# A change to a kernel

A Trainium2 kernel in raw Bass. Each change is traced through the code before it is run; then its result is given, and at the end why.

## The inputs

From the reference program:

~~~python
kernel_name = 'mk_decoder_postln_d1_seqx_r4_33bc7c'
~~~

The reference program's inputs, by name, type and shape:

~~~text
x: float32 [16, 256, 256]
ctx_2048: float32 [16, 77, 512]
L0_attn_Wqkv: float32 [256, 768]
L0_attn_Wproj: float32 [256, 256]
L0_attn_bproj: float32 [256]
L0_xattn_w_qkv: float32 [768, 256]
L0_xattn_w_proj: float32 [256, 256]
L0_xattn_b_proj: float32 [256]
L0_ffn_router_w: float32 [8, 256]
L0_ffn_router_b: float32 [8]
L0_ffn_gate_w: float32 [8, 1024, 256]
L0_ffn_up_w: float32 [8, 1024, 256]
L0_ffn_down_w: float32 [8, 256, 1024]
~~~

## The kernel

This version passes the check below. Parts that the changes do not touch are left out, as marked.

~~~python
import concourse.bass as bass
from concourse import mybir
from contextlib import ExitStack
B, N, C, H, D = 16, 256, 256, 16, 16
NCTX = 77
BAND = 8
P = 128
TT = N // P
KT = C // P
WIN = P + BAND
W0 = [0, N - WIN]
NK = N + NCTX
EPS = 1e-5
SCALE = float(D) ** -0.5
NE, F = 8, 1024
FM = F // P
TM = 256
TMT = TM // P
WDQ = 4
MM = 2
MP = FM // MM
NTILE = (2 * B * N + NE * (TM - 1)) // TM
CAP = B * N + TM
SPARE = NE * CAP
NSLOT = SPARE + TM
LEVELS = (B * N + TM - 1) // TM
NTOK = B * N // P
UNITS, HU = 4, 4
PAIRS = UNITS // 2
MASKED = -1e30
PLANES = {"q": [(0, 3), (0, 2), (0, 1)], "k": [(0, 3), (1, 3), (2, 3)]}
ROWS = 6 * D
AHEAD = 8
GROUP = 4
ROUNDS = NTOK // GROUP
HALVES = 2
SIZES = [P, P, TT * WIN, NE, NE * LEVELS, NE * NE, NTILE * NE, NE, B * TT, TMT]
IDENT, UPPER, MASK, EXPERT, LEVEL, LOWER, TILE, REGION, TOKEN, NOWHERE, NCONST = [sum(SIZES[:i]) for i in range(11)]
CX = C + 4
AT_TOKEN, AT_EXPERT, AT_GATE, AT_MORE = range(C, CX)
class Step:
    def __init__(self, s, par, half, low, high):
        self.s, self.par, self.half, self.low, self.high = s, par, half, low, high
    def since(self, n):
        return self.low >= n
    def before(self, n):
        return self.high < n
def steps(eng, body, total=B, front=4, back=2, chain=None, per_pair=0, lanes=2):
# ... lines 49 to 55 left out
        for par in range(lanes):
# ... lines 57 to 61 left out
    for s in range(total - back, total):
        body(Step(s, s % lanes, s // lanes, s, s))
def alone(eng):
    eng.nop(nofuse=True)
class Chain:
    def __init__(self, eng, sem):
        self.eng, self.sem, self.at, self.inside = eng, sem, 0, None
    def mark(self, ins):
        self.at = self.at + 1
        if self.inside is not None:
            self.inside += 1
        ins.then_inc(self.sem, 1)
    def wait(self, apart=False):
        self.eng.wait_ge(self.sem, self.at)
        if apart:
            alone(self.eng)
    def link(self, ins, apart=False):
        self.mark(ins)
        self.wait(apart)
def kept_at(b, plane):
    return 2 - plane if b else plane
def project_first(nc, hbm, kept):
    fp32, bf16 = mybir.dt.float32, mybir.dt.bfloat16
    ALU = mybir.AluOpType
    ctx = ExitStack()
    with ctx:
        def sb(name, shape, dt=fp32):
            return ctx.enter_context(nc.sbuf_tensor(name, shape, dt))
        def sem(name):
            return ctx.enter_context(nc.semaphore(name))
# ... lines 92 to 99 left out
        ps = [[ctx.enter_context(nc.psum_tensor(f"a_ps{a}{b}", [P, 512], fp32)) for b in range(3)]
# ... lines 101 to 105 left out
        high_ready, res_ready, mid_ready = sem("a_high_ready"), sem("a_res_ready"), sem("a_mid_ready")
# ... lines 107 to 151 left out
        def _(pe):
            pe.wait_ge(weights_loaded, 16)
            def project(st):
                pe.wait_ge(x_loaded[st.par], st.half * 32 + 32)
                if st.since(2):
                    pe.wait_ge(res_ready, st.s * 3 - 3)
                    pe.wait_ge(v_ready, st.s - 1)
                for b, filled in ((0, q_filled), (1, k_filled)):
# ... lines 160 to 173 left out
        def _(act):
# ... lines 175 to 185 left out
            def split(st):
                if st.since(2):
                    act.wait_ge(stored[st.par], st.half * 64)
                act.wait_ge(x_loaded[st.par], st.half * 32 + 32)
                nc.scalar.copy(cplanes[:, st.par, kept_at(1, 0)], cT[:, st.par]).then_inc(high_ready, 1)
                for b, filled in ((0, q_filled), (1, k_filled)):
                    act.wait_ge(filled, st.s + 1)
                    nc.scalar.copy(planes[:, st.par, b, kept_at(b, 0)], ps[st.par][b][:]).then_inc(high_ready, 1)
                act.wait_ge(res_ready, st.s * 3 + 1)
                nc.scalar.copy(cplanes[:, st.par, kept_at(1, 1)], cres[:, st.par]).then_inc(mid_ready, 1)
                for b in range(2):
                    act.wait_ge(res_ready, st.s * 3 + (b + 2))
                    nc.scalar.copy(planes[:, st.par, b, kept_at(b, 1)], res[:, st.par, b]).then_inc(mid_ready, 1)
                act.wait_ge(v_filled, st.s + 1)
                nc.scalar.copy(vo[:, st.par, :, :, 0:D],
# ... lines 201 to 203 left out
        def _(dve):
            nc.vector.memset(vo[:, :, :, :, D:], 1.0).then_inc(ones_set, 1)
            def split(st):
                dve.wait_ge(high_ready, st.s * 3 + 1)
                nc.vector.tensor_tensor(cres[:, st.par], cT[:, st.par], cplanes[:, st.par, kept_at(1, 0)],
                                        ALU.subtract).then_inc(res_ready, 1)
                for b in range(2):
                    dve.wait_ge(high_ready, st.s * 3 + (b + 2))
                    nc.vector.tensor_tensor(res[:, st.par, b], ps[st.par][b][:],
                                            planes[:, st.par, b, kept_at(b, 0)], ALU.subtract).then_inc(res_ready, 1)
                dve.wait_ge(mid_ready, st.s * 3 + 1)
                nc.vector.tensor_tensor(cplanes[:, st.par, kept_at(1, 2)], cres[:, st.par],
# ... lines 216 to 224 left out
            nc.vector.tensor_copy(kept["trib"][:], const[:, UPPER:UPPER + P])
# ... lines 226 to 229 left out
        def _(pool):
            chain = Chain(pool, pool_seq)
            chain.link(nc.gpsimd.memset(kept["ks"][ROWS:ROWS + 3], 1.0))
            chain.link(nc.gpsimd.memset(kept["va"][:, :, :, :, D:], 1.0))
            chain.link(nc.gpsimd.memset(kept["onesb"][:], 1.0))
            chain.link(nc.gpsimd.memset(kept["eps"][:], EPS))
            chain.link(nc.gpsimd.memset(kept["count"][:], 0.0))
def load_qk(sp, hbm, kept, cross, s, par, half):
    hs = slice(half * H // HALVES, (half + 1) * H // HALVES)
    which, keys = ("2", NK) if cross else ("1", N)
    for name, dst, n in (("q", kept["qs"], N), ("k", kept["ks"], keys)):
        view, row = hbm[name + which].rearrange("s l (d h) t -> s (l d) h t", h=H), 0
        for lo, hi in PLANES[name]:
            sp.dma_start(dst[row:row + (hi - lo) * D, par, hs, 0:n],
                         view[bass.ds(s, 1), lo * D:hi * D, hs].rearrange("a p h t -> p (a h) t")
                         ).then_inc(kept["qk_loaded" + which][par][half], 16)
            row += (hi - lo) * D
def load_rest(sp, hbm, kept, cross, s, par):
    which = "2" if cross else "1"
    loaded, va = kept["rest_loaded" + which][par], kept["va"]
    sp.dma_start(va[:, par, 0:TT].rearrange("p t h d -> p t (h d)"),
                 hbm["v" + which][bass.ds(s, 1)].rearrange("a (t p) n -> p (a t) n", p=P)).then_inc(loaded, 16)
    sp.dma_start(kept["resid"][:, par], hbm["x1" if cross else "x"][bass.ds(s, 1)].rearrange(
        "a (t p) n -> p (a t) n", p=P)).then_inc(loaded, 16)
    if cross:
        sp.dma_start(va[0:NCTX, par, TT, :, 0:D], hbm["ctx"][bass.ds(s, 1), :, C:].rearrange(
            "a p (h d) -> p (a h) d", h=H)).then_inc(loaded, 16)
def attention(nc, hbm, kept, cross):
    fp32, bf16, i32, u32 = mybir.dt.float32, mybir.dt.bfloat16, mybir.dt.int32, mybir.dt.uint32
    ALU, ACT, AX = mybir.AluOpType, mybir.ActivationFunctionType, mybir.AxisListType
# ... lines 260 to 263 left out
    tiles = H * TT if cross else H
# ... lines 265 to 267 left out
    with ctx:
        def sb(name, shape, dt=fp32):
            return ctx.enter_context(nc.sbuf_tensor(u + name, shape, dt))
        def sem(name):
            return ctx.enter_context(nc.semaphore(u + name))
        def bank(name):
            return ctx.enter_context(nc.psum_tensor(u + name, [P, 512], fp32))
# ... lines 275 to 278 left out
        nm = sb("nm", [P, 2, H, TT])
        nmr = sb("nmr", [P, 2, TT, H])
        nmp = sb("nmp", [P, 2, TT, 3, H], bf16)
        nmT = sb("nmT", [3 * H, 2, N], bf16)
# ... lines 283 to 298 left out
        if cross:
# ... lines 300 to 305 left out
            hotb = sb("hotb", [P, TT, NE], bf16)
# ... lines 307 to 309 left out
            gate = sb("gate", [P, TT])
            place = sb("place", [P, TT, NE])
            pick = sb("pick", [P, TT * 2, NE])
            slotf = sb("slotf", [P, TT * 2])
            slot = sb("slot", [P, 2, TT * 2], u32)
            base = kept["count"]
        else:
            w = kept["wx"]
            res = sb("res", [P, 2, KT * N])
            planes = sb("planes", [P, 2, 3, KT * N], bf16)
            vo = sb("vo", [P, TT, H, 2 * D])
        st_bank = [bank(f"st{i}") for i in range(2)]
        tl_bank = bank("tl")
        sm_bank = [bank(f"sm{i}") for i in range(2)]
        pv_bank = bank("pv")
        m0, m1 = bank("m0"), bank("m1")
        mx_bank = m0 if cross else tl_bank
        ones_set = sem("ones_set")
        which = "2" if cross else "1"
        qk_loaded, rest_loaded = kept["qk_loaded" + which], kept["rest_loaded" + which]
        nm_loaded = [sem(f"nm_loaded{i}") for i in range(2)]
        sm_filled, sm_drained = sem("sm_filled"), sem("sm_drained")
        st_filled, st_drained = sem("st_filled"), sem("st_drained")
        tl_filled, tl_drained = sem("tl_filled"), sem("tl_drained")
        pv_filled, pv_drained, on_ready = sem("pv_filled"), sem("pv_drained"), sem("on_ready")
        nmp_ready, nm_filled, nm_drained = sem("nmp_ready"), sem("nm_filled"), sem("nm_drained")
        op_filled, resid_ready = sem("op_filled"), sem("resid_ready")
        stats_ready, rstd_ready, xn_ready = sem("stats_ready"), sem("rstd_ready"), sem("xn_ready")
# ... lines 338 to 350 left out
            v_drained, planes_ready = sem("v_drained"), sem("planes_ready")
            p_stored = sem("p_stored")
        block = ctx.enter_context(nc.Block())
        def tail(body, st, *args):
            if st.since(1):
                body(Step(st.s - 1, 1 - st.par, st.half - (1 - st.par), st.low - 1, st.high - 1), *args)
        def following_maximum(body, st, n):
            if n < tiles - ahead and st.before(B - 1):
                body(Step(st.s + 1, 1 - st.par, st.half + st.par, st.low + 1, st.high + 1), ahead + n)
            if tiles - ahead <= n < tiles and st.before(B - 2):
                body(Step(st.s + 2, st.par, st.half + 1, st.low + 2, st.high + 2), n - (tiles - ahead))
        @block.sync
        def _(sp):
            def load_maxima(st):
                sp.wait_ge(nm_drained, st.s + 1)
                for pl in range(3):
                    sp.dma_start(qs[ROWS + pl:ROWS + pl + 1, st.par], nmT[pl * H:pl * H + H, st.par]
                                 ).then_inc(nm_loaded[st.par], 16)
# ... lines 369 to 374 left out
            def store_x(st):
                sp.wait_ge(xn_ready, st.s + 1)
                sp.dma_start(x_out[bass.ds(st.s, 1)].rearrange("a (t p) n -> p (a t) n", p=P), xn[:, st.par, :, 0:C]
                             ).then_inc(x_stored[st.par], 16)
            def store_projected(st):
                sp.wait_ge(planes_ready, st.s * 2 + 2)
                for b, name in ((0, "q2"), (1, "k2")):
                    sp.dma_start(hbm[name][bass.ds(st.s, 1), :, :, 0:N].rearrange(
                        "a l (m p) t -> p (a l) m t", p=P), planes[:, b].rearrange(
                        "p l (m t) -> p l m t", m=KT)).then_inc(p_stored, 16)
                sp.wait_ge(v_drained, st.s + 1)
                alone(sp)
                sp.dma_start(hbm["v2"][bass.ds(st.s, 1)].rearrange("a (t p) n -> p (a t) n", p=P),
                             vo[:].rearrange("p t h d -> p t (h d)")).then_inc(p_stored, 16)
# ... lines 389 to 423 left out
            store_x(last)
            if not cross:
                store_projected(last)
                sp.wait_ge(p_stored, 48 * B)
            for par in range(2):
                sp.wait_ge(x_stored[par], 16 * B // 2)
        @block.tensor
        def _(pe):
            def maximum(st, n):
                h, t = (n // TT, n % TT) if cross else (n, 0)
                if h % (H // HALVES) == 0 and t == 0:
                    pe.wait_ge(qk_loaded[st.par][h // (H // HALVES)], (st.half + 1) * 6 * 16)
                if st.since(1) or n >= 2:
                    pe.wait_ge(sm_drained, st.s * tiles + (n - 1))
                out = sm_bank[n % 2]
                if cross:
                    last = nc.tensor.matmul(out[:, 0:NK], qs[0:ROWS, st.par, h, t * P:(t + 1) * P],
                                            ks[0:ROWS, st.par, h, 0:NK], start=True, stop=True)
                else:
                    nc.tensor.matmul(out[:, 0:TT * WIN], identb[:], maskb[:], start=True, stop=False,
                                     skip_group_check=True)
                    for t in range(TT):
                        last = nc.tensor.matmul(
                            out[:, t * WIN:(t + 1) * WIN], qs[0:ROWS, st.par, h, t * P:(t + 1) * P],
                            ks[0:ROWS, st.par, h, W0[t]:W0[t] + WIN], start=False, stop=(t == TT - 1),
                            skip_group_check=True)
                last.then_inc(sm_filled, 1)
            def scores(st, h):
# ... lines 452 to 469 left out
            def scores_context(st, pair):
                if st.since(1) or pair >= 1:
                    pe.wait_ge(tl_drained, st.s * (H // 2) + pair)
                for e in range(2):
                    last = nc.tensor.matmul(tl_bank[0:NCTX, e * N:(e + 1) * N],
                                            ks[:, st.par, pair * 2 + e, N:], qs[:, st.par, pair * 2 + e],
                                            start=True, stop=True)
                last.then_inc(tl_filled, 1)
            def weigh(st, g, c):
# ... lines 479 to 486 left out
                for j in range(HU):
                    kc = NCTX if c == TT else P
                    lhsT = va[0:kc, st.par, c, g * HU + j]
                    if c == TT:
                        cols, rhs = slice(0, N), pt[:, g % 2, j]
                    elif cross:
                        cols, rhs = slice(0, N), pm[:, g % 2, j, c * N:(c + 1) * N]
                    else:
                        cols, rhs = slice(W0[c], W0[c] + WIN), pm[:, g % 2, j, c * WIN:(c + 1) * WIN]
                    last = nc.tensor.matmul(pv_bank[32 * j:32 * j + 32, cols], lhsT, rhs, start=(c == 0),
                                            stop=(c == chunks - 1), skip_group_check=True)
                if c == chunks - 1:
                    last.then_inc(pv_filled, 1)
            def turn_maxima(st):
                pe.wait_ge(nmp_ready, st.s + 1)
                if cross and st.since(2):
                    pe.wait_ge(lg_drained, st.s - 1)
                if not cross and st.since(1):
                    pe.wait_ge(nm_drained, st.s)
                alone(pe)
                out = mx_bank[0:3 * H, 0:N // 2].bitcast(bf16)
                for t in range(TT):
                    last = nc.tensor.transpose(out[:, t * P:(t + 1) * P],
                                               nmp[:, st.par, t].rearrange("p l h -> p (l h)"), identb[:])
                last.then_inc(nm_filled, 1)
            def project(st, t, a):
                if a == 0:
                    if t == 0:
                        pe.wait_ge(resid_ready, st.s + 1)
                        if cross:
                            pe.wait_ge(nm_drained, st.s + 2 if st.before(B - 1) else B)
                        elif st.since(1):
                            pe.wait_ge(v_drained, st.s)
                    nc.tensor.matmul(m0[:, t * C:(t + 1) * C], ident, resid[:, st.par, t], start=True, stop=False)
                if t == 0:
                    pe.wait_ge(on_ready, st.s * PAIRS + (a + 1))
                last = nc.tensor.matmul(m0[:, t * C:(t + 1) * C], on[:, a, t * P:(t + 1) * P], wp[:, a],
                                        start=False, stop=(a == PAIRS - 1))
                if t == TT - 1 and a == PAIRS - 1:
                    last.then_inc(op_filled, 1)
            def turn_x(st):
                pe.wait_ge(xn_ready, st.s + 1)
                if st.since(1):
                    pe.wait_ge(rk_drained if cross else res_ready, st.s if cross else st.s * 2)
                for k in range(KT):
                    for t in range(TT):
                        last = nc.tensor.transpose(m1[:, k * N + t * P:k * N + (t + 1) * P],
                                                   xn[:, st.par, t, k * P:(k + 1) * P], ident)
                last.then_inc(tr_filled, 1)
            def project_part(b, out):
                for m in range(KT):
                    for k in range(KT):
                        last = nc.tensor.matmul(out[:, m * N:(m + 1) * N], w[:, k, b * C + m * P:b * C + (m + 1) * P],
                                                xnT[:, k], start=(k == 0), stop=(k == KT - 1))
                return last
            def project_q(st):
                pe.wait_ge(tr_drained, st.s + 1)
                project_part(0, m0).then_inc(q_filled, 1)
            def project_k(st):
                project_part(1, m1).then_inc(k_filled, 1)
            def project_v(st):
                pe.wait_ge(res_ready, st.s * 2 + 1)
                for t in range(TT):
                    for k in range(KT):
                        last = nc.tensor.matmul(m0[:, t * C:(t + 1) * C], xnT[:, k, t * P:(t + 1) * P],
                                                w[:, k, 2 * C:], start=(k == 0), stop=(k == KT - 1))
                last.then_inc(v_filled, 1)
            def logits(st):
                pe.wait_ge(tr_drained, st.s + 1)
                for t in range(TT):
                    for k in range(KT):
                        last = nc.tensor.matmul(m0[:, t * NE:(t + 1) * NE], xnT[:, k, t * P:(t + 1) * P], rw[:, k],
                                                start=(k == 0), stop=(k == KT - 1))
                last.then_inc(lg_filled, 1)
            def ranks(st):
                pe.wait_ge(hot_ready, st.s + 1)
                nc.tensor.matmul(m1[:, 0:NE], trib[:], hotb[:, 0], start=True, stop=True)
                nc.tensor.matmul(m1[:, NE:2 * NE], onesb[:], hotb[:, 0], start=True, stop=False)
                nc.tensor.matmul(m1[:, NE:2 * NE], trib[:], hotb[:, 1], start=False, stop=True)
                nc.tensor.matmul(m1[:, 2 * NE:3 * NE], onesb[:], hotb[:, 0], start=True, stop=False)
                nc.tensor.matmul(m1[:, 2 * NE:3 * NE], onesb[:], hotb[:, 1], start=False, stop=True
                                 ).then_inc(rk_filled, 1)
            first = Step(0, 0, 0, 0, 0)
            for n in range(tiles):
                maximum(first, n)
            turn_maxima(first)
            for n in range(ahead):
                maximum(Step(1, 1, 0, 1, 1), n)
            def step(st):
                nxt = Step(st.s + 1, 1 - st.par, st.half + st.par, st.low + 1, st.high + 1)
                n = 0
                def then(piece, *args):
                    piece(*args)
                    more_maxima()
                def weigh_between(st, g):
                    for c in range(chunks):
                        weigh(st, g, c)
                        if c < 2:
                            more_maxima()
                def more_maxima():
                    nonlocal n
                    following_maximum(maximum, st, n)
                    n += 1
                for pair in range(H // 2):
# ... lines 591 to 606 left out
                    if pair == 4:
                        then(tail, turn_x, st)
                        weigh_between(st, 1)
                        then(tail, logits if cross else project_q, st)
                    if pair == 5 and not cross:
                        tail(project_k, st)
                    if pair == 6 and not cross:
                        for c in range(chunks):
                            weigh(st, 2, c)
                if cross:
                    if st.before(B - 1):
                        turn_maxima(nxt)
                    tail(ranks, st)
                    weigh_between(st, 2)
                    weigh_between(st, 3)
                else:
                    tail(project_v, st)
                    for c in range(chunks):
                        weigh(st, 3, c)
            steps(pe, step)
            last = Step(B - 1, 1, B // 2 - 1, B - 1, B - 1)
            for t in range(TT):
                for a in range(PAIRS):
# ... lines 630 to 639 left out
        def _(act):
            chain = Chain(act, act_seq)
            nc.scalar.preload_act_table_set("natural_log_exp_and_others")
            def probabilities(st, pair):
# ... lines 644 to 650 left out
                                         scale=SCALE).then_inc(st_drained, 1)
                if cross:
                    act.wait_ge(tl_filled, st.s * (H // 2) + (pair + 1))
                    nc.scalar.activation(pt[:, g % 2, pair % 2 * 2:pair % 2 * 2 + 2], tl_bank[0:NCTX].rearrange(
                        "p (e t) -> p e t", e=2), ACT.Exp, scale=SCALE).then_inc(tl_drained, 1)
            def drain_maxima(st):
                act.wait_ge(nm_filled, st.s + 1)
                if st.since(2):
                    act.wait_ge(nm_loaded[st.par], st.half * 48)
                nc.scalar.copy(nmT[:, st.par], mx_bank[0:3 * H, 0:N // 2].bitcast(bf16)).then_inc(nm_drained, 1)
            def drain_x(st):
                act.wait_ge(tr_filled, st.s + 1)
                if st.since(1):
                    act.wait_ge(lg_filled if cross else v_filled, st.s)
                nc.scalar.copy(xnT[:].rearrange("p k t -> p (k t)"), m1[:]).then_inc(tr_drained, 1)
            def high_q(st):
                if st.since(1):
                    act.wait_ge(p_stored, st.s * 48)
                act.wait_ge(q_filled, st.s + 1)
                nc.scalar.copy(planes[:, 0, kept_at(0, 0)], m0[:]).then_inc(high_ready, 1)
            def high_k(st):
                act.wait_ge(k_filled, st.s + 1)
                nc.scalar.copy(planes[:, 1, kept_at(1, 0)], m1[:]).then_inc(high_ready, 1)
            def drain_v(st):
                if not st.since(1):
                    act.wait_ge(ones_set, 1)
                act.wait_ge(v_filled, st.s + 1)
                nc.scalar.copy(vo[:, :, :, 0:D], m0[:].rearrange("p (t h d) -> p t h d", t=TT, h=H)
                               ).then_inc(v_drained, 1)
            def gates(st):
                act.wait_ge(gap_ready, st.s + 1)
                nc.scalar.activation(egap[:], gap[:], ACT.Exp).then_inc(egap_ready, 1)
            def spread(st):
                act.wait_ge(stats_ready, st.s + 1)
                chain.link(nc.scalar.activation(lnv[:, st.par], mv[:, st.par, :, 1], ACT.Ln, bias=eps[:]))
                nc.scalar.activation(rstd[:, st.par], lnv[:, st.par], ACT.Exp, scale=-0.5).then_inc(rstd_ready, 1)
            def norm(st):
                act.wait_ge(shift_ready, st.s + 1)
                if st.since(2):
                    act.wait_ge(x_stored[st.par], st.half * 16)
                    if cross:
                        act.wait_ge(scattered[st.par], st.half * 64)
                for t in range(TT):
                    last = nc.scalar.activation(xn[:, st.par, t, 0:C], m0[:, t * C:(t + 1) * C], ACT.Identity,
                                                bias=shift[:, st.par, t:t + 1], scale=newton[:, st.par, t:t + 1])
                last.then_inc(xn_ready, 1)
# ... lines 697 to 728 left out
        def _(dve):
            chain = Chain(dve, dve_seq)
            if not cross:
                nc.vector.memset(vo[:, :, :, D:], 1.0).then_inc(ones_set, 1)
            def maximum(st, n):
                if n == 0 and st.since(2):
                    dve.wait_ge(nmp_ready, st.s - 1)
                dve.wait_ge(sm_filled, st.s * tiles + (n + 1))
                if cross:
                    nc.vector.reduce_max(nm[:, st.par, n // TT, n % TT:n % TT + 1], sm_bank[n % 2][:, 0:NK], AX.X,
                                         negate=True).then_inc(sm_drained, 1)
                else:
                    nc.vector.reduce_max(nm[:, st.par, n], sm_bank[n % 2][:, 0:TT * WIN].rearrange(
                        "p (t n) -> p t n", t=TT), AX.X, negate=True).then_inc(sm_drained, 1)
            def turn_out(st, g):
                dve.wait_ge(pv_filled, st.s * UNITS + (g + 1))
                nc.vector.transpose(turned[:, g % 2], pv_bank[:, 0:N]).then_inc(pv_drained, 1)
            def blocks(a):
                return a.rearrange("p (b r) -> p b r", r=32)
            def invert(st, g):
                dve.wait_ge(pv_drained, st.s * UNITS + (g + 1))
                chain.mark(nc.vector.reciprocal(rden[:, g % 2], blocks(turned[:, g % 2])[:, :, D:D + 1]))
            def divide(st, g):
                chain.wait()
                at = g % 2 * D
                chain.mark(nc.vector.tensor_tensor(blocks(joined[:])[:, :, at:at + D],
                                                   blocks(turned[:, g % 2])[:, :, 0:D], rden[:, g % 2].to_broadcast([P, N // 32, D]), ALU.mult))
            def turn_back(st, g):
                chain.wait(apart=True)
                if g == 1 and st.since(1):
                    dve.wait_ge(op_filled, st.s)
                    alone(dve)
                nc.vector.transpose(on[:, g // 2], joined[:]).then_inc(on_ready, 1)
            def statistics(st):
                dve.wait_ge(op_filled, st.s + 1)
                alone(dve)
                for t in range(TT):
                    last = nc.vector.bn_stats(stats[:, t], m0[:, t * C:(t + 1) * C])
                chain.mark(last)
            def collect(st):
                chain.wait(apart=True)
                for t in range(TT):
                    last = nc.vector.bn_aggr(mv[:, st.par, t], stats[:, t])
                last.then_inc(stats_ready, 1)
# ... lines 773 to 790 left out
            def residue(st, b, out):
                dve.wait_ge(high_ready, st.s * 2 + (b + 1))
                if st.since(1):
                    dve.wait_ge(planes_ready, st.s * 2)
                nc.vector.tensor_tensor(res[:, b], out[:], planes[:, b, kept_at(b, 0)], ALU.subtract
                                        ).then_inc(res_ready, 1)
            def residue_q(st):
                residue(st, 0, m0)
            def residue_k(st):
                residue(st, 1, m1)
            def choose(st, n):
                if n == 0:
                    dve.wait_ge(lg_filled, st.s + 1)
                    nc.vector.tensor_tensor(logit[:].rearrange("p t e -> p (t e)"), m0[:, 0:TT * NE],
                                            rb[:].rearrange("p t e -> p (t e)"), ALU.add).then_inc(lg_drained, 1)
                elif n == 1:
                    dve.wait_ge(lg_drained, st.s + 1)
                    alone(dve)
                    for t in range(TT):
                        last = nc.vector.max(top[:, t], logit[:, t])
                    chain.mark(last)
                elif n == 2:
                    chain.wait(apart=True)
                    for t in range(TT):
                        last = nc.vector.max_index(topi[:, t], top[:, t], logit[:, t])
# ... lines 816 to 825 left out
                else:
                    chain.wait()
                    hv = hot[:].rearrange("p (t k) e -> p t k e", t=TT)
                    nc.vector.tensor_tensor(hotb[:], hv[:, :, 0], hv[:, :, 1], ALU.add).then_inc(hot_ready, 1)
            def weights(st, n):
                if n == 0:
                    dve.wait_ge(egap_ready, st.s + 1)
                    chain.mark(nc.vector.tensor_scalar(oneg[:], egap[:], 1.0, None, ALU.add))
                elif n == 1:
                    chain.wait()
                    chain.mark(nc.vector.reciprocal(gate[:], oneg[:]))
                else:
                    chain.wait()
                    chain.link(nc.vector.tensor_tensor(xn[:, st.par, :, AT_GATE], egap[:], gate[:], ALU.mult))
                    nc.vector.tensor_tensor(xn[:, st.par, :, AT_MORE], gate[:], xn[:, st.par, :, AT_GATE], ALU.subtract)
                    nc.vector.tensor_copy(xn[:, st.par, :, AT_EXPERT], idxf[:, :, 0]).then_inc(gates_ready, 1)
            def assign(st, n):
                if n == 0:
                    dve.wait_ge(rk_filled, st.s + 1)
                    if st.since(1):
                        dve.wait_ge(rk_drained, st.s)
                    chain.mark(nc.vector.tensor_tensor(
                        place[:], m1[:, 0:TT * NE].rearrange("p (t e) -> p t e", t=TT),
                        base[:].unsqueeze(1).to_broadcast([P, TT, NE]), ALU.add))
                elif n == 1:
                    chain.wait()
                    nc.vector.tensor_tensor(base[:], m1[:, TT * NE:(TT + 1) * NE], base[:], ALU.add
                                            ).then_inc(rk_drained, 1)
                    chain.mark(nc.vector.tensor_tensor(
                        place[:], place[:], const[:, REGION:REGION + NE].unsqueeze(1).to_broadcast([P, TT, NE]),
                        ALU.add))
                elif n == 2:
                    chain.wait()
                    for t in range(TT):
                        last = nc.vector.tensor_tensor(pick[:, 2 * t:2 * t + 2], hot[:, 2 * t:2 * t + 2],
                                                       place[:, t:t + 1].to_broadcast([P, 2, NE]), ALU.mult)
                    chain.mark(last)
                elif n == 3:
                    chain.wait()
                    chain.mark(nc.vector.reduce_sum(slotf[:], pick[:], AX.X))
# ... lines 866 to 927 left out
        def _(pool):
            chain = Chain(pool, pool_seq)
            def split_maxima(st):
                pool.wait_ge(sm_drained, st.s * tiles + tiles)
                if st.since(2):
                    pool.wait_ge(nm_filled, st.s - 1)
                alone(pool)
                v = nm[:, st.par].rearrange("p h t -> p t h")
                chain.link(nc.gpsimd.tensor_copy(nmp[:, st.par, :, 0], v))
                chain.link(nc.gpsimd.tensor_tensor(nmr[:, st.par], v, nmp[:, st.par, :, 0], ALU.subtract), apart=True)
                chain.link(nc.gpsimd.tensor_copy(nmp[:, st.par, :, 1], nmr[:, st.par]))
                nc.gpsimd.tensor_tensor(nmp[:, st.par, :, 2], nmr[:, st.par], nmp[:, st.par, :, 1],
                                        ALU.subtract).then_inc(nmp_ready, 1)
            def low(st):
                for b in range(2):
                    pool.wait_ge(res_ready, st.s * 2 + (b + 1))
                    if st.since(1) and b == 0:
                        pool.wait_ge(p_stored, st.s * 48)
                    alone(pool)
                    chain.link(nc.gpsimd.tensor_copy(planes[:, b, kept_at(b, 1)], res[:, b]))
                    nc.gpsimd.tensor_tensor(planes[:, b, kept_at(b, 2)], res[:, b], planes[:, b, kept_at(b, 1)],
                                            ALU.subtract
                                            ).then_inc(planes_ready, 1)
# ... lines 951 to 964 left out
            def add_bias(st):
                pool.wait_ge(rest_loaded[st.par], (st.half + 1) * (3 if cross else 2) * 16)
                alone(pool)
                nc.gpsimd.tensor_tensor(resid[:, st.par], resid[:, st.par], bias[:], ALU.add).then_inc(resid_ready, 1)
            split_maxima(Step(0, 0, 0, 0, 0))
            def step(st):
                add_bias(st)
                if st.before(B - 1):
                    split_maxima(Step(st.s + 1, 1 - st.par, st.half + st.par, st.low + 1, st.high + 1))
                tail(scatter if cross else low, st)
# ... lines 975 to 982 left out
def experts(nc, hbm, kept):
    fp32, fp32r, i32, u32 = mybir.dt.float32, mybir.dt.float32r, mybir.dt.int32, mybir.dt.uint32
    ALU, ACT, AX = mybir.AluOpType, mybir.ActivationFunctionType, mybir.AxisListType
    ctx = ExitStack()
    with ctx:
        def sb(name, shape, dt=fp32):
            return ctx.enter_context(nc.sbuf_tensor("e_" + name, shape, dt))
        def sem(name):
            return ctx.enter_context(nc.semaphore("e_" + name))
        def bank(name):
            return ctx.enter_context(nc.psum_tensor("e_" + name, [P, 512], fp32))
# ... lines 994 to 1009 left out
        tiles = sb("tiles", [P, NE])
# ... lines 1011 to 1038 left out
        DM = FM // WDQ
        def slots(name, row):
            return hbm[name][bass.ds(row, TM)].rearrange("(t p) n -> p t n", p=P)
        def following(st):
            return Step(st.s + 1, 1 - st.par, st.half + st.par, st.low + 1, st.high + 1)
# ... lines 1044 to 1047 left out
            def pad(experts, padded):
                for e in experts:
                    row = sp.value_load(tail_of[0:1, e:e + 1], min_val=0, max_val=SPARE - TM)
                    sp.dma_start(slots("xs", row), zeros[:]).then_inc(padded, 16)
# ... lines 1052 to 1083 left out
            def turn(st):
                pe.wait_ge(xs_loaded[st.par], st.half * 16 + 16)
                for k in range(KT):
                    for t in range(TMT):
                        last = nc.tensor.transpose(t_bank[:, k * TM + t * P:k * TM + (t + 1) * P],
                                                   xs[:, st.par, t, k * P:(k + 1) * P], const[:, IDENT:IDENT + P])
                last.then_inc(x_filled, 1)
# ... lines 1091 to 1124 left out
        def _(act):
            def gu_part(st, g):
                if g == 0:
                    act.wait_ge(gu_loaded[st.par], st.half * 32 + 32)
                cut = slice(g * MM * P, (g + 1) * MM * P)
                nc.scalar.copy(gu_hi[:, :, :, cut], gu_raw[:, st.par, :, :, cut]).then_inc(gu_high, 1)
            def x_part(st):
                act.wait_ge(x_filled, st.s + 1)
                nc.scalar.copy(x_hi[:].rearrange("p k t -> p (k t)"), t_bank[:]).then_inc(x_high, 1)
            first = Step(0, 0, 0, 0, 0)
            for g in range(MP):
# ... lines 1136 to 1138 left out
            def tile(st):
                for g in range(MP):
# ... lines 1141 to 1148 left out
                    act.wait_ge(h_ready, st.s * MP + (g + 1))
                    nc.scalar.copy(h_hi[:, g * MM:(g + 1) * MM], h[:, g % 2]).then_inc(h_high, 1)
                if st.before(NTILE - 1):
                    x_part(following(st))
# ... lines 1153 to 1167 left out
            def table(at, *shape):
                n = 1
                for x in shape:
                    n *= x
                v = const[:, at:at + n]
                return v.rearrange("p (a b) -> p a b", b=shape[-1]) if len(shape) == 2 else v
# ... lines 1174 to 1194 left out
            def gu_part(st, g):
                dve.wait_ge(gu_high, st.s * MP + (g + 1))
                cut = slice(g * MM * P, (g + 1) * MM * P)
                nc.vector.tensor_tensor(gu_lo[:, :, :, cut], gu_raw[:, st.par, :, :, cut], gu_hi[:, :, :, cut],
                                        ALU.subtract).then_inc(gu_split, 1)
            def x_part(st):
                dve.wait_ge(x_high, st.s + 1)
                nc.vector.tensor_tensor(x_lo[:].rearrange("p k t -> p (k t)"), t_bank[:],
                                        x_hi[:].rearrange("p k t -> p (k t)"), ALU.subtract).then_inc(x_split, 1)
# ... lines 1204 to 1225 left out
        def _(pool):
            chain = Chain(pool, pool_seq)
            pool.wait_ge(map_ready, 1)
            def gates(st):
# ... lines 1230 to 1241 left out
                nc.gpsimd.tensor_tensor(gate[:, st.par], gate[:, st.par], xs[:, st.par, :, AT_GATE], ALU.add
                                        ).then_inc(gate_ready, 1)
            def add(st):
                pool.wait_ge(gate_ready, st.s + 1)
                if st.since(1):
                    pool.wait_ge(added, st.s * (TMT * 16))
                else:
                    pool.wait_ge(rows_clear, 16)
                for t in range(TMT):
                    pool.wait_ge(y_ready, st.s * TMT + (t + 1))
                    alone(pool)
                    pool.indirect_dma_start(
                        out=hbm["sum"], out_offset=bass.IndirectOffsetOnAxis(ap=home[:, st.par, t:t + 1], axis=0),
                        in_=y[:, st.par, t], in_offset=None, compute_op=ALU.add).then_inc(added, 16)
            def split(st):
                for q in range(WDQ):
                    if q == 0:
                        pool.wait_ge(wd_loaded, st.s * 16 + 16)
                        if st.since(2):
                            pool.wait_ge(y_ready, st.s * TMT - TMT)
                        alone(pool)
                    cut = slice(q * DM, (q + 1) * DM)
                    chain.link(nc.gpsimd.tensor_copy(wd[:, st.par, cut, 0], wd_raw[:, cut]))
                    nc.gpsimd.tensor_tensor(wd[:, st.par, cut, 1], wd_raw[:, cut], wd[:, st.par, cut, 0], ALU.subtract
                                            ).then_inc(wd_split, 1)
            gates(Step(0, 0, 0, 0, 0))
            split(Step(0, 0, 0, 0, 0))
            def step(st):
                if st.before(NTILE - 1):
                    split(following(st))
                    gates(following(st))
                add(st)
            steps(pool, step, chain=chain, per_pair=4 + 2 * WDQ, total=NTILE, front=2, back=1)
            pool.wait_ge(added, NTILE * TMT * 16)
def finish(nc, hbm):
    fp32 = mybir.dt.float32
    ALU, ACT = mybir.AluOpType, mybir.ActivationFunctionType
    ctx = ExitStack()
    with ctx:
        def sb(name, shape, dt=fp32):
            return ctx.enter_context(nc.sbuf_tensor("o_" + name, shape, dt))
        def sem(name):
            return ctx.enter_context(nc.semaphore("o_" + name))
# ... lines 1285 to 1299 left out
        def part(i):
            return slice(i * GROUP, (i + 1) * GROUP)
        def rows(name, i):
            return hbm[name].rearrange("b (t p) n -> p (b t) n", p=P)[:, part(i)]
        @block.sync
        def _(sp):
            for i in range(ROUNDS):
                sp.dma_start(x[:, part(i)], rows("x2", i)).then_inc(loaded[i], 16)
            for i in range(ROUNDS):
                sp.wait_ge(out_ready, i + 1)
                sp.dma_start(rows("out", i), out[:, part(i)]).then_inc(stored, 16)
            sp.wait_ge(stored, ROUNDS * 16)
# ... lines 1312 to 1316 left out
            def spread(i):
                act.wait_ge(stats_ready, i + 1)
                chain.link(nc.scalar.activation(lnv[:, part(i)], mv[:, part(i), 1], ACT.Ln, bias=eps[:]))
                nc.scalar.activation(rstd[:, part(i)], lnv[:, part(i)], ACT.Exp, scale=-0.5).then_inc(rstd_ready, 1)
            def norm(i):
                act.wait_ge(shift_ready, i + 1)
                for t in range(GROUP * i, GROUP * i + GROUP):
                    last = nc.scalar.activation(out[:, t], x[:, t], ACT.Identity,
                                                bias=shift[:, t:t + 1], scale=newton[:, t:t + 1])
                last.then_inc(out_ready, 1)
# ... lines 1327 to 1335 left out
            def statistics(i):
                dve.wait_ge(loaded[i], 16)
                for t in range(GROUP * i, GROUP * i + GROUP):
                    last = nc.vector.bn_stats(stats[:, t], x[:, t])
                chain.link(last, apart=True)
                for t in range(GROUP * i, GROUP * i + GROUP):
                    last = nc.vector.bn_aggr(mv[:, t], stats[:, t])
                last.then_inc(stats_ready, 1)
            def refine(i):
                dve.wait_ge(rstd_ready, i + 1)
                r, t1, mean, var = rstd[:, part(i)], newton[:, part(i)], mv[:, part(i), 0], mv[:, part(i), 1]
                chain.link(nc.vector.tensor_tensor(t1, r, r, ALU.mult))
                chain.link(nc.vector.scalar_tensor_tensor(t1, var, EPS, t1, ALU.add, ALU.mult))
                chain.link(nc.vector.tensor_scalar(t1, t1, -0.5, 1.5, ALU.mult, ALU.add))
                chain.link(nc.vector.tensor_tensor(t1, t1, r, ALU.mult))
                nc.vector.scalar_tensor_tensor(shift[:, part(i)], mean, -1.0, t1, ALU.mult, ALU.mult
                                               ).then_inc(shift_ready, 1)
# ... lines 1353 to 1357 left out
def program(nc, hbm):
    fp32, bf16 = mybir.dt.float32, mybir.dt.bfloat16
    def scratch(name, shape, dt=fp32):
        hbm[name] = nc.dram_tensor("scratch_" + name, shape, dt, kind="Internal").ap()
# ... lines 1362 to 1371 left out
    with ExitStack() as ctx:
        routed = {name: ctx.enter_context(nc.sbuf_tensor(name + "s", [P, n], fp32))
                  for name, n in (("count", NE), ("const", NCONST))}
        routed.update(
            gu_raw=ctx.enter_context(nc.sbuf_tensor("gu_raw", [P, 2, 2, KT, F], fp32)),
            wd_raw=ctx.enter_context(nc.sbuf_tensor("wd_raw", [P, FM, C], fp32)),
            gu_loaded=[ctx.enter_context(nc.semaphore(f"gu_loaded{i}")) for i in range(2)],
            wd_loaded=ctx.enter_context(nc.semaphore("wd_loaded")))
        first = ctx.enter_context(ExitStack())
        def keep(name, shape, dt=fp32):
            return first.enter_context(nc.sbuf_tensor(name, shape, dt))
# ... lines 1383 to 1397 left out
        for which in "12":
            kept["qk_loaded" + which] = [[ctx.enter_context(nc.semaphore(f"qk{which}_loaded{a}{b}"))
                                          for b in range(HALVES)] for a in range(2)]
            kept["rest_loaded" + which] = [ctx.enter_context(nc.semaphore(f"rest{which}_loaded{a}")) for a in range(2)]
        project_first(nc, hbm, kept)
        attention(nc, hbm, kept, cross=False)
        attention(nc, hbm, kept, cross=True)
# ... lines 1405 to 1407 left out
def constants():
# ... lines 1409 to 1417 left out
    out[:, LEVEL:LEVEL + NE * LEVELS] = np.tile(np.arange(LEVELS) * TM, NE)
# ... lines 1419 to 1425 left out
def kernel(x, ctx_2048, L0_attn_Wqkv, L0_attn_Wproj, L0_attn_bproj, L0_xattn_w_qkv, L0_xattn_w_proj,
# ... lines 1427 to 1430 left out
    def lay(a, *order):
        return np.ascontiguousarray(np.transpose(np.asarray(a), order))
    def heads_last(a, axis):
        shape = a.shape
        a = a.reshape(*shape[:axis], H, D, *shape[axis + 1:])
        return np.ascontiguousarray(np.swapaxes(a, axis, axis + 1)).reshape(shape)
    def qkv(a):
        return np.concatenate([heads_last(a[:, :C], 1), heads_last(a[:, C:2 * C], 1), a[:, 2 * C:]], axis=1)
    def project(a):
        return np.ascontiguousarray(a.reshape(PAIRS, 2, HU, D, C).transpose(2, 1, 3, 0, 4).reshape(P, PAIRS, C))
    def up(a):
        a = np.asarray(a).reshape(NE, F, KT, P)
        return np.ascontiguousarray(a.transpose(0, 3, 2, 1).reshape(NE, P, KT * F))
    def down(a):
        a = np.asarray(a).reshape(NE, C, FM, P)
        return np.ascontiguousarray(a.transpose(0, 3, 2, 1).reshape(NE, P, FM * C))
# ... lines 1447 to 1458 left out
    hbm = {n: nc.dram_tensor("in_" + n, a.shape, mybir.dt.from_np(a.dtype), kind="ExternalInput").ap()
           for n, a in arrays.items()}
    hbm["out"] = nc.dram_tensor("out_x", [B, N, C], mybir.dt.float32, kind="ExternalOutput").ap()
# ... lines 1462 to 1465 left out
~~~

## The check

Each version is built for the chip and then run in the instruction-level simulator with its race detector on. The run must end, and the outputs must be finite and agree with the reference within bounds. A version can fail by a data race, a semaphore race, a deadlock, NaN or inf, wrong values, a read of memory that it has not written, or a refusal by the build. The simulator fills memory that was never written with NaN and refuses most reads of bytes that still belong to an earlier tile.

## Change 1, to the kernel above

~~~diff
--- before.py
+++ after.py
@@ -320,10 +320,13 @@
             vo = sb("vo", [P, TT, H, 2 * D])
         st_bank = [bank(f"st{i}") for i in range(2)]
         tl_bank = bank("tl")
-        sm_bank = [bank(f"sm{i}") for i in range(2)]
+        sms = 3 if cross else 2
+        sm_bank = [bank(f"sm{i}") for i in range(sms)]
         pv_bank = bank("pv")
-        m0, m1 = bank("m0"), bank("m1")
-        mx_bank = m0 if cross else tl_bank
+        m0 = bank("m0")
+        m1 = m0 if cross else bank("m1")
+        mx_bank, mx_at = (pv_bank, N) if cross else (tl_bank, 0)
+        rk_at = TT * NE if cross else 0
         ones_set = sem("ones_set")
         which = "2" if cross else "1"
         qk_loaded, rest_loaded = kept["qk_loaded" + which], kept["rest_loaded" + which]
@@ -433,9 +436,10 @@
                 h, t = (n // TT, n % TT) if cross else (n, 0)
                 if h % (H // HALVES) == 0 and t == 0:
                     pe.wait_ge(qk_loaded[st.par][h // (H // HALVES)], (st.half + 1) * 6 * 16)
-                if st.since(1) or n >= 2:
-                    pe.wait_ge(sm_drained, st.s * tiles + (n - 1))
-                out = sm_bank[n % 2]
+                if st.since(1) or n >= sms:
+                    last = n - sms if n >= sms else (tiles - 1) // sms * sms + n - (0 if n <= (tiles - 1) % sms else sms) - tiles
+                    pe.wait_ge(sm_drained, st.s * tiles + (last + 1))
+                out = sm_bank[n % sms]
                 if cross:
                     last = nc.tensor.matmul(out[:, 0:NK], qs[0:ROWS, st.par, h, t * P:(t + 1) * P],
                                             ks[0:ROWS, st.par, h, 0:NK], start=True, stop=True)
@@ -499,12 +503,10 @@
                     last.then_inc(pv_filled, 1)
             def turn_maxima(st):
                 pe.wait_ge(nmp_ready, st.s + 1)
-                if cross and st.since(2):
-                    pe.wait_ge(lg_drained, st.s - 1)
-                if not cross and st.since(1):
+                if st.since(1):
                     pe.wait_ge(nm_drained, st.s)
                 alone(pe)
-                out = mx_bank[0:3 * H, 0:N // 2].bitcast(bf16)
+                out = mx_bank[0:3 * H, mx_at:mx_at + N // 2].bitcast(bf16)
                 for t in range(TT):
                     last = nc.tensor.transpose(out[:, t * P:(t + 1) * P],
                                                nmp[:, st.par, t].rearrange("p l h -> p (l h)"), identb[:])
@@ -513,10 +515,8 @@
                 if a == 0:
                     if t == 0:
                         pe.wait_ge(resid_ready, st.s + 1)
-                        if cross:
-                            pe.wait_ge(nm_drained, st.s + 2 if st.before(B - 1) else B)
-                        elif st.since(1):
-                            pe.wait_ge(v_drained, st.s)
+                        if st.since(1):
+                            pe.wait_ge(rk_drained if cross else v_drained, st.s)
                     nc.tensor.matmul(m0[:, t * C:(t + 1) * C], ident, resid[:, st.par, t], start=True, stop=False)
                 if t == 0:
                     pe.wait_ge(on_ready, st.s * PAIRS + (a + 1))
@@ -526,8 +526,8 @@
                     last.then_inc(op_filled, 1)
             def turn_x(st):
                 pe.wait_ge(xn_ready, st.s + 1)
-                if st.since(1):
-                    pe.wait_ge(rk_drained if cross else res_ready, st.s if cross else st.s * 2)
+                if st.since(1) and not cross:
+                    pe.wait_ge(res_ready, st.s * 2)
                 for k in range(KT):
                     for t in range(TT):
                         last = nc.tensor.transpose(m1[:, k * N + t * P:k * N + (t + 1) * P],
@@ -560,12 +560,12 @@
                 last.then_inc(lg_filled, 1)
             def ranks(st):
                 pe.wait_ge(hot_ready, st.s + 1)
-                nc.tensor.matmul(m1[:, 0:NE], trib[:], hotb[:, 0], start=True, stop=True)
-                nc.tensor.matmul(m1[:, NE:2 * NE], onesb[:], hotb[:, 0], start=True, stop=False)
-                nc.tensor.matmul(m1[:, NE:2 * NE], trib[:], hotb[:, 1], start=False, stop=True)
-                nc.tensor.matmul(m1[:, 2 * NE:3 * NE], onesb[:], hotb[:, 0], start=True, stop=False)
-                nc.tensor.matmul(m1[:, 2 * NE:3 * NE], onesb[:], hotb[:, 1], start=False, stop=True
-                                 ).then_inc(rk_filled, 1)
+                own, second, both = (m1[:, rk_at + i * NE:rk_at + (i + 1) * NE] for i in range(3))
+                nc.tensor.matmul(own, trib[:], hotb[:, 0], start=True, stop=True)
+                nc.tensor.matmul(second, onesb[:], hotb[:, 0], start=True, stop=False)
+                nc.tensor.matmul(second, trib[:], hotb[:, 1], start=False, stop=True)
+                nc.tensor.matmul(both, onesb[:], hotb[:, 0], start=True, stop=False)
+                nc.tensor.matmul(both, onesb[:], hotb[:, 1], start=False, stop=True).then_inc(rk_filled, 1)
             first = Step(0, 0, 0, 0, 0)
             for n in range(tiles):
                 maximum(first, n)
@@ -657,7 +657,7 @@
                 act.wait_ge(nm_filled, st.s + 1)
                 if st.since(2):
                     act.wait_ge(nm_loaded[st.par], st.half * 48)
-                nc.scalar.copy(nmT[:, st.par], mx_bank[0:3 * H, 0:N // 2].bitcast(bf16)).then_inc(nm_drained, 1)
+                nc.scalar.copy(nmT[:, st.par], mx_bank[0:3 * H, mx_at:mx_at + N // 2].bitcast(bf16)).then_inc(nm_drained, 1)
             def drain_x(st):
                 act.wait_ge(tr_filled, st.s + 1)
                 if st.since(1):
@@ -735,10 +735,10 @@
                     dve.wait_ge(nmp_ready, st.s - 1)
                 dve.wait_ge(sm_filled, st.s * tiles + (n + 1))
                 if cross:
-                    nc.vector.reduce_max(nm[:, st.par, n // TT, n % TT:n % TT + 1], sm_bank[n % 2][:, 0:NK], AX.X,
+                    nc.vector.reduce_max(nm[:, st.par, n // TT, n % TT:n % TT + 1], sm_bank[n % sms][:, 0:NK], AX.X,
                                          negate=True).then_inc(sm_drained, 1)
                 else:
-                    nc.vector.reduce_max(nm[:, st.par, n], sm_bank[n % 2][:, 0:TT * WIN].rearrange(
+                    nc.vector.reduce_max(nm[:, st.par, n], sm_bank[n % sms][:, 0:TT * WIN].rearrange(
                         "p (t n) -> p t n", t=TT), AX.X, negate=True).then_inc(sm_drained, 1)
             def turn_out(st, g):
                 dve.wait_ge(pv_filled, st.s * UNITS + (g + 1))
@@ -845,11 +845,11 @@
                     if st.since(1):
                         dve.wait_ge(rk_drained, st.s)
                     chain.mark(nc.vector.tensor_tensor(
-                        place[:], m1[:, 0:TT * NE].rearrange("p (t e) -> p t e", t=TT),
+                        place[:], m1[:, rk_at:rk_at + TT * NE].rearrange("p (t e) -> p t e", t=TT),
                         base[:].unsqueeze(1).to_broadcast([P, TT, NE]), ALU.add))
                 elif n == 1:
                     chain.wait()
-                    nc.vector.tensor_tensor(base[:], m1[:, TT * NE:(TT + 1) * NE], base[:], ALU.add
+                    nc.vector.tensor_tensor(base[:], m1[:, rk_at + TT * NE:rk_at + (TT + 1) * NE], base[:], ALU.add
                                             ).then_inc(rk_drained, 1)
                     chain.mark(nc.vector.tensor_tensor(
                         place[:], place[:], const[:, REGION:REGION + NE].unsqueeze(1).to_broadcast([P, TT, NE]),
~~~

### Trace

1. Hunks in order.
 - Bank allocation: `sms` is 3 in cross and 2 otherwise. In cross `m1` becomes `m0`, `mx_bank, mx_at` becomes `pv_bank, N`, and `rk_at` is `TT * NE` = 16.
 - PE `maximum`: new wait value on `sm_drained`, bank `n % sms`.
 - `turn_maxima`: the cross wait on `lg_drained` goes, `nm_drained >= st.s` now serves both variants, and the columns become `mx_at:mx_at + N // 2`.
 - `project`: the cross wait on `nm_drained` becomes `rk_drained >= st.s`.
 - `turn_x`: the cross wait on `rk_drained` goes.
 - `ranks`: output columns start at `rk_at`.
 - `drain_maxima` on ACT: the `mx_at` columns.
 - DVE `maximum`: `n % sms`.
 - `assign`: reads at `rk_at`.

2. PSUM space. Cross has st 2, tl 1, sm 3, pv 1, m0 1, which is 8 banks of 2 KiB. The non-cross pass has 2+1+2+1+2 = 8. Both fit.

3. Does the new `sm_drained` expression name the right earlier tile? In cross, tiles = H*TT = 32 and sms = 3, so (tiles-1)//3*3 = 30 and 31 % 3 = 1.
 - n=0: last = 30+0-0-32 = -2, wait s*32-1. Tile 30 of the previous step used bank 0, and its drain is increment s*32-1.
 - n=1: last = -1, wait s*32, tile 31 in bank 1.
 - n=2: last = 30+2-3-32 = -3, wait s*32-2, tile 29 in bank 2.
 - n=3: last = 0, wait s*32+1. n=31: last = 28, wait s*32+29.
 Non-cross, 16 tiles and sms = 2: n=0 gives 14-16 = -2, wait s*16-1, the same as the old s*16+(0-1); n=5 gives s*16+4, also the old value. In step 0, n<sms needs no wait. The local `last` is reassigned by the matmul before `last.then_inc(sm_filled, 1)`. DVE reads with the same `n % sms`. The counting is exact.

4. m0 and m1 as one bank in cross. The chain for one tail step is project, statistics and norm, turn_x, drain_x, logits, choose, ranks, assign, next project.
 - turn_x waits `xn_ready >= st.s + 1`, which ACT's norm raises after reading m0. Norm waits `shift_ready`, downstream of the DVE statistics, so both readers are finished.
 - logits waits `tr_drained`, raised by the ACT copy out of m1 (now m0).
 - ranks waits `hot_ready`. DVE reads m0 for logits once, into `logit`, before raising `lg_drained`, and `choose` waits for that at n=1.
 - project of step s waits `rk_drained >= s`, so ranks of s-1 have been read. The first read in `assign`, at n==0, is waited for by the `chain.wait()` at n==1, before the increment.
 Reads and writes of m0 alternate correctly.

5. Can ranks at columns 16:40 break logits at 0:16? `start=True` clears has_written bits of the bank, not data. Logits is a finished group by then. In ranks, `own` is complete alone, and `second` and `both` each open and close before the next opens. No partial sum is overwritten.

6. Does the earlier `rk_drained` wait in project close a cycle? `ranks` of a tail step is issued at the end of PE's step, and the next `project` comes through later code. DVE must reach assign n==1 before it blocks on `op_filled`. DVE's step order is left out, so this stays open without being a finding.

7. The moved maxima: bank pv, fp32 columns 256:384, partitions 0:48. The other users of that bank are `weigh`, writing `pv_bank[32 * j:32 * j + 32, cols]` with cols 0:256 over all four quadrants, and `turn_out`, reading `pv_bank[:, 0:N]` on DVE. Columns are disjoint, so data bytes never overlap. The Trainium skill's PSUM page, however, makes the hazard per bank and 32-partition quadrant: a TensorE write beside a ScalarE or VectorE access at disjoint columns is still a collision. The maxima occupy quadrants 0 and 1, which `weigh` also writes for j = 0 and 1.

8. The first call, `turn_maxima(first)`, is followed by ACT's drain. Scores need the maxima rows in `qs`, loaded by SP only after `sp.wait_ge(nm_drained, st.s + 1)`. `weigh(0, 0, 0)` needs probabilities from those scores. The drain is therefore finished before the first write to pv. This trip is safe, assuming the unseen `scores` wait on `nm_loaded`.

9. A middle trip, st.s = 5. After the pair loop PE runs:
 - `turn_maxima(nxt)`, with `nmp_ready >= 7` and `nm_drained >= 6`, transposes into pv columns 256:384, then raises `nm_filled` to 7;
 - `tail(ranks, st)`, which waits `hot_ready`;
 - `weigh_between(st, 2)`, whose first matmuls write pv partitions 0:128, columns 0:256.
 On ACT, `act.wait_ge(nm_filled, st.s + 1)` releases at 7, and the copy reads `mx_bank[0:3 * H, mx_at:...]` from pv, raising `nm_drained` to 7. Does PE wait for `nm_drained >= 7` before weigh(5, 2)? The wait inside turn_maxima is for 6. The old wait in `project`, for st.s + 2, is deleted and protected m0 anyway. Ranks waits only on a DVE semaphore about the previous step's routing.

10. Could weigh's own unseen waits imply that drain? Its head is partly left out. Its natural inputs are pm and pt for heads 8 to 11, pairs 4 and 5. PE issued the scores of pairs 6 and 7 before turn_maxima, and the two `st_bank` buffers force ACT to have drained the earlier pairs by then. Thus group 2's probabilities can be ready before ACT's drain of the new maxima even starts. A `pv_drained` wait would come from DVE and concern group 1. Neither orders the ACT read. The diff adds nothing to `weigh`.

11. The opposite edge: the transposes against DVE's `turn_out(st, 1)`, which reads pv columns 0:256 in all quadrants. Group 1 is weighed at pair 4. turn_maxima has no `pv_drained` wait. It does wait `nmp_ready`, behind `sm_drained` for every tile of step 6, which may come later on the DVE queue than `turn_out(st, 1)`. The DVE order is not printed, so this edge may be covered. Finding 9 does not depend on it.

12. Last trip: at st.s = 15, `if st.before(B - 1)` skips turn_maxima, so the exposure covers steps 0 to 14. Numerically the transposes sit between finished groups 1 and 2, and group 2 opens with `start=(c == 0)`, so accumulation is intact.

13. Weighing. Bank count, drain arithmetic and m0 sharing hold. What remains is PE's weigh of group 2 against ACT's `drain_maxima(nxt)` in the same bank and quadrants, with no printed semaphore between them. It is present from step 0, before any output is compared. A hidden wait in `weigh`, or a detector that looks at bytes only, would let it through. The possible cycle in step 6 ranks lower. The forecast is an unordered PSUM bank conflict.

Verdict before the run: it fails with a data race (chance of passing: 27 in 100).

### Result

The version failed with a data race.

~~~text
PsumBankConflict: PSUM bank conflict (core 0): PE WRITE(c_pv) and the earlier DVE READ(c_pv) both use PSUM bank 6, partitions 0-31, and nothing orders them: the earlier instruction is DVE instruction #831 and engine PE is only synchronized with DVE instructions through #829.
Prior Instruction I-8036 : DVE StreamTranspose wait:S[c_pv_filled]>=2 out=[dt.float32@c_turned_set+256:[[512, 128], [1, 256]]] in=[dt.float32@c_pv_set:[[512, 128], [1, 256]]]  update:S[c_pv_drained]++1
Current Instruction I-5294 :  PE Matmult out=[dt.bfloat16@c_pv_set+512:[[1024, 48], [1, 128]]] in=[dt.bfloat16@identb_set:[[128, 128], [1, 128]], dt.bfloat16@c_nmp_set+96:[[192, 128], [1, 48]]] start_tensor_calc=True stop_tensor_calc=True is_transpose=True tile_size=(128, 64) tile_position=(0, 0) 
Prior Instruction Traceback:
  File 
~~~

## Trying a fix

The prior access is DVE #831, `turn_out` of step 0, group 1 (`c_pv_filled` >= 2, `turned`+256). The current one is PE's transpose into `c_pv_set`+512, bf16 units, so fp32 column 256; `c_nmp_set`+96 is parity 1, hence `turn_maxima(nxt)` for step 1. PE knows DVE only through #829. The traceback is cut. The line `mx_bank, mx_at = (pv_bank, N) if cross` set this off: step 11's open edge, with step 9's edge behind it. A repair needs the maxima in a bank whose users are ordered. In `m0`, `lg_drained` orders the logits read, `rk_drained` in `project` the ranks read, and one wait on `nm_drained` before `ranks` orders the ACT copy. Staying in `pv_bank`, with `turn_maxima(nxt)` left ahead of `ranks`, would take for instance a `pv_drained` wait ahead of `ranks`, which could deadlock if DVE likely awaits `rk_filled` first.

~~~diff
--- before.py
+++ after.py
@@ -326,5 +326,5 @@
         m0 = bank("m0")
         m1 = m0 if cross else bank("m1")
-        mx_bank, mx_at = (pv_bank, N) if cross else (tl_bank, 0)
+        mx_bank, mx_at = (m0 if cross else tl_bank), 0
         rk_at = TT * NE if cross else 0
         ones_set = sem("ones_set")
@@ -504,4 +504,6 @@
             def turn_maxima(st):
                 pe.wait_ge(nmp_ready, st.s + 1)
+                if cross and st.since(2):
+                    pe.wait_ge(lg_drained, st.s - 1)
                 if st.since(1):
                     pe.wait_ge(nm_drained, st.s)
@@ -617,4 +619,5 @@
                     if st.before(B - 1):
                         turn_maxima(nxt)
+                        pe.wait_ge(nm_drained, st.s + 2)
                     tail(ranks, st)
                     weigh_between(st, 2)
~~~

The maxima leave `pv_bank`, so neither `turn_out` nor `weigh` meets them. In `m0` they follow the drained logits and are copied out before `ranks` and the next `project`; the count is st.s + 2 because `first` adds one drain. The bank total stays 8. The risks are deadlocks: the new wait if ACT's left-out order puts the drain behind later work, and the earlier `rk_drained` wait in `project`. Both depend on left-out queue orders, but neither shows a printed cycle. Chance of passing: 70 in 100.

The patched version passed the check.

The pass bears out that moving the maxima to `m0`, with its waits, removes the conflict; the patched version was not run on a chip. It cures the fault and keeps the third `sm_bank` and the shared `m0`, but gives up `pv_bank` for the maxima and, between `turn_maxima(nxt)` and `ranks`, PE running on during ACT's copy. No hunk was tested alone. The `pv_drained` deadlock was a guess at left-out DVE lines.

## Why change 1 failed

The deciding rule, from the message and the Trainium skill's PSUM page, is that PSUM accesses of two engines conflict by bank and 32-partition quadrant, so disjoint columns do not separate them. Before the change the cross maxima stood in `m0`, outside pv, guarded by the waits on `lg_drained` in `turn_maxima` and on `nm_drained` in `project`.

A chip would be harmed if the two accesses overlap: the PSUM page reports an error and wrong data for a TensorE write beside a VectorE read.

The trace in hindsight. The outcome was reached mainly through another pair. Steps 9 and 10 blamed `weigh` of group 2 against ACT's `drain_maxima`. The reported pair is in step 11, which found no `pv_drained` wait but left the edge open as "may be covered". The message settles that: it is not covered.

Step 13 is false in "What remains is PE's weigh of group 2 against ACT's": the edge against `turn_out(st, 1)` remained too. The detector judges banks, which settles step 13's doubt about bytes.

No run reported the weigh and ACT pair. The patched version lacks it, since its maxima are outside pv. Steps 8 and 10 rested on left-out lines of `scores` and `weigh`; steps 6 and 11 on the unseen DVE order. Step 6's cycle did not stop the patched version, which keeps the `rk_drained` wait in `project`. Step 3's counts hold on recount.

To carry over. When a PSUM tile moves into spare columns of another bank, list every engine that touches that bank and quadrant, and find what orders each pair of accesses by different engines, in both directions. A wait that reaches the other access through a chain of semaphores is enough.
